# A change to a kernel

A Trainium2 kernel in raw Bass. Each change is traced through the code before it is run; then its result is given, and at the end why.

## The inputs

The reference program's inputs, by name, type and shape:

~~~text
x: float32 [3327, 512]
adj: int32 [3327, 3327]
L0_gnn_w_self: float32 [512, 512]
L0_gnn_w_neigh: float32 [512, 512]
L1_gnn_W: float32 [512, 512]
L1_gnn_a: float32 [256, 1]
L2_gnn_W_lin: float32 [512, 512]
L2_gnn_attn_w: float32 [128]
L3_gnn_W_self: float32 [512, 512]
L3_gnn_b_self: float32 [512]
L3_gnn_W_nb: float32 [512, 512]
L3_gnn_b_nb: float32 [512]
L3_gnn_W_comb: float32 [1024, 512]
L3_gnn_b_comb: float32 [512]
~~~

## The kernel

This version passes the check below. Parts that the changes do not touch are left out, as marked.

~~~python
import concourse.bass as bass
from concourse import mybir
from contextlib import ExitStack
P = 128
N, D = 3327, 512
T = (N + P - 1) // P
NP = T * P
TAIL = N - (T - 1) * P
SPLIT = 120
K = D // P
HALF = NP // 2
CT = 4
CW = CT * P
# ... lines 14 to 20 stand in the diff
BF16 = mybir.dt.bfloat16
# ... lines 22 to 27 stand in the diff
class Chain:
    def __init__(self, eng, sem, per_step=0, step=0):
        self.eng, self.sem, self.at, self.per, self.n = eng, sem, step * per_step, per_step, 0
    def __call__(self, ins):
        self.n += 1
        ins.then_inc(self.sem, 1)
        self.eng.wait_ge(self.sem, self.at + self.n)
    def done(self):
        assert self.n == self.per, (self.n, self.per)
def warm(t):
    return t >= 2
def in_pairs(n, body):
    for t in range(n):
        body(t, t % 2)
def in_fours(n, body):
    for s in range(n):
        body(s, s % 4)
# ... lines 45 to 50 stand in the diff
    def __init__(self, nc, ctx, x, adj, w):
        def sb(name, shape, dt=F32):
            return ctx.enter_context(nc.sbuf_tensor("l0_" + name, shape, dt, side="right"))
        def sem(name):
            return ctx.enter_context(nc.semaphore("l0_" + name))
        self.x, self.adj, self.w = x, adj, w
        self.rows = [sb(f"rows{i}", [P, HALF], I32) for i in range(2)]
        self.x0row = sb("x0row", [P, NP])
        self.w0 = sb("w0", [P, K, D])
        self.w1 = sb("w1", [P, K, D])
        self.avec = sb("avec", [P, D // 2])
        self.nrow = sb("nrow", [P, D])
        self.xin = [sb(f"xin{i}", [P, D]) for i in range(2)]
        self.consts_in, self.x0_in = sem("consts_in"), sem("x0_in")
        self.folds_stored = sem("folds_stored")
        self.rows_in = [sem(f"rows_in{i}") for i in range(2)]
        self.x_in = [sem(f"x_in{i}") for i in range(2)]
    def load(self, sp):
# ... lines 69 to 76 stand in the diff
def weights_block(nc, w, scr, ident, ones, first, done_with):
    with ExitStack() as ctx:
        def sb(name, shape, dt=F32):
            return ctx.enter_context(nc.sbuf_tensor("w_" + name, shape, dt))
        def sem(name):
            done_with.append(nc.alloc_semaphore("w_" + name))
            return done_with[-1]
# ... lines 84 to 100 left out
        loaded, consts, matrix_done, bank_read, chain = (
            sem("loaded"), sem("consts"), sem("matrix_done"), sem("bank_read"), sem("chain"))
# ... lines 103 to 111 left out
        def _(sp):
            def rows(ap):
                return ap.rearrange("(k p) c -> p k c", p=P)
            w_comb = rows(w["L3_gnn_W_comb"])
            for i, n in enumerate(folded):
                sp.dma_start(src[n][:], rows(w[n])).then_inc(mat_in[n], 16)
                sp.dma_start(comb[:, i * K:(i + 1) * K, :], w_comb[:, i * K:(i + 1) * K, :]).then_inc(comb_in[i], 16)
            for n in turned:
                sp.dma_start(src[n][:], rows(w[n])).then_inc(mat_in[n], 16)
            sp.dma_start(wneigh[:], rows(w["L0_gnn_w_neigh"])).then_inc(loaded, 16)
# ... lines 122 to 134 left out
        def _(act):
            tail = (T - 1) * P
            x0_in = w["x"][0:tail, 0:1].rearrange("(t p) a -> p (t a)", p=P)
            with nc.allow_non_contiguous_dma("the first column of x, a row of it to a partition"):
                act.dma_start(x0col[:, 0:T - 1], x0_in).then_inc(x0col_in, 16)
                act.wait_ge(x0col_zero, 1)
                for lo, hi in ((0, SPLIT), (SPLIT, TAIL)):
                    act.dma_start(x0col[lo:hi, T - 1:T], w["x"][tail + lo:tail + hi, 0:1]).then_inc(x0col_in, 16)
            for c in range(NCH):
                w0 = chunk_tiles(c) * P
                act.wait_ge(x0_done, c + 1)
                nc.scalar.copy(first.x0row[:, c * CW:c * CW + w0], px0[c % 2][:, 0:w0]).then_inc(first.x0_in, 1)
        @block.gpsimd
        def _(pool):
# ... lines 149 to 152 left out
            nc.gpsimd.memset(ones[:], 1.0).then_inc(consts, 1)
# ... lines 154 to 212 left out
        def _(dve):
            link = Chain(dve, chain)
# ... lines 215 to 223 left out
            link(nc.vector.reduce_sum(nsum[:], wneigh[:], AX.X))
            for k in range(K):
                last = nc.vector.tensor_scalar(ndiag[:, k, :], ident[:], nsum[:, k:k + 1], None, ALU.mult)
            last.then_inc(diag_ready, 1)
            dve.wait_ge(matrix_done, m + 1)
            nc.vector.tensor_tensor(bias[:], ps[m % 2][:], bcomb[:], ALU.add).then_inc(bank_read, 1)
# ... lines 230 to 232 left out
def layer0_block(nc, x, adj, first, scr, ident, adjT, h, scores, degree, hmean, ones):
    H, d = 4, 128
    with ExitStack() as ctx:
        def sb(name, shape, dt=F32):
            return ctx.enter_context(nc.sbuf_tensor("l0_" + name, shape, dt))
        def pb(name, shape, dt=F32):
            return ctx.enter_context(nc.psum_tensor("l0_" + name, shape, dt))
        def sem(name):
            return ctx.enter_context(nc.semaphore("l0_" + name))
# ... lines 242 to 256 stand in the diff
        mv = sb("mv", [P, 2])
# ... lines 258 to 338 stand in the diff
                if exists(j - 1):
                    late(j - 1, 1 - b)
            skewed(body)
            for b in range(2):
                pool.wait_ge(x1_stored[b], 16 * (T // 2))
# ... lines 344 to 360 stand in the diff
                    pe.wait_ge(xT_ready, t)
                for k in range(K):
                    last = nc.tensor.transpose(p_x[:, k * P:(k + 1) * P], xin[b][:, k * P:(k + 1) * P], ident[:])
                last.then_inc(px_done, 1)
            def project0(t):
                pe.wait_ge(xT_ready, t + 1)
                if not (t == 0):
                    pe.wait_ge(y_read, t)
                for k in range(K):
                    last = nc.tensor.matmul(p_y[:], xT[:, k, :], w0[:, k, :], start=(k == 0), stop=(k == K - 1))
                last.then_inc(y_done, 1)
            def transpose1(t, b):
                pe.wait_ge(x1_ready, t + 1)
                if not (t == 0):
                    pe.wait_ge(x1T_ready, t)
                for k in range(K):
                    last = nc.tensor.transpose(p_x1[:, k * P:(k + 1) * P], x1[b][:, k * P:(k + 1) * P], ident[:])
                last.then_inc(px1_done, 1)
            def project1(t):
                pe.wait_ge(x1T_ready, t + 1)
                if not (t == 0):
                    pe.wait_ge(h_ready, t)
                for k in range(K):
# ... lines 384 to 427 stand in the diff
                    act.wait_ge(y_done, t)
                nc.scalar.copy(xT[:].rearrange("p k c -> p (k c)"), p_x[:]).then_inc(xT_ready, 1)
            def turned1(t):
# ... lines 431 to 437 stand in the diff
            def projected(t):
# ... lines 439 to 446 stand in the diff
                if exists(j - 1):
                    turned1(j - 1)
# ... lines 449 to 456 stand in the diff
                    root(j)
# ... lines 458 to 468 stand in the diff
                if hf == 0 and warm(t):
                    dve.wait_ge(s_ready, t - 1)
# ... lines 471 to 484 stand in the diff
                    nc.vector.memset(rows[hf][96:P, :], 0).then_inc(last_pad, 1)
            def head_scores(t):
                dve.wait_ge(h_ready, t + 1)
                for k in range(2 * H):
                    last = nc.vector.scalar_tensor_tensor(
                        out=prod[:, k * d:(k + 1) * d], in0=h[:, t, k % H, 0:d], scalar=1.0,
                        in1=avec[:, k // H * d:(k // H + 1) * d], op0=ALU.mult, op1=ALU.mult,
                        accum_out=scores[:, bass.ds(t, 1), k])
                last.then_inc(score_done, 1)
                dve.wait_ge(score_done, t + 1)
            def norm(t, b):
                first = t == 0
                link = Chain(dve, chain, 2, t)
                res = x1[b]
                if warm(t):
# ... lines 500 to 502 left out
                nc.vector.scalar_tensor_tensor(out=s[:], in0=degree[:, bass.ds(t, 1)], scalar=1.0, in1=s1[b][:],
                                               op0=ALU.min, op1=ALU.mult).then_inc(s_guarded, 1)
                dve.wait_ge(s_guarded, t + 1)
# ... lines 506 to 508 left out
                nc.vector.scalar_tensor_tensor(out=res[:], in0=nrow[:], scalar=s[:], in1=p_y[:],
                                               op0=ALU.mult, op1=ALU.add).then_inc(y_read, 1)
                dve.wait_ge(y_read, t + 1)
                nc.vector.scalar_tensor_tensor(out=res[:], in0=res[:], scalar=0.0, in1=xin[b][:],
                                               op0=ALU.max, op1=ALU.add).then_inc(res_done, 1)
# ... lines 514 to 516 left out
                link(nc.vector.bn_aggr(mv[:], st[:]))
                nc.vector.tensor_scalar(ve[:], mv[:, 1:2], EPS, None, ALU.add).then_inc(var_ready, 1)
                link.done()
            def scale(t, b):
                res = x1[b]
                dve.wait_ge(std_ready, t + 1)
                nc.vector.reciprocal(rstd[:], sd[:]).then_inc(rstd_ready, 1)
                dve.wait_ge(rstd_ready, t + 1)
                nc.vector.tensor_scalar(x1[b][:], res[:], mv[:, 0:1], rstd[:], ALU.subtract,
                                        ALU.mult).then_inc(x1_ready, 1)
            def body(j, b):
                if exists(j + 2):
                    sums(j + 2, b, 0)
                if exists(j - 2):
                    head_scores(j - 2)
                if exists(j):
                    norm(j, b)
                if exists(j + 2):
                    sums(j + 2, b, 1)
                if exists(j):
# ... lines 537 to 542 stand in the diff
    def __init__(self, nc, ctx, tag, H, x_old, x_new, rho_rows, ident, h, scores, extra, mean):
        self.nc, self.ctx, self.tag, self.H, self.d = nc, ctx, tag, H, D // H
        self.ident, self.h, self.scores, self.extra, self.mean = ident, h, scores, extra, mean
        self.rho_rows = rho_rows
        self.x_in_t = x_old.rearrange("(t p) c -> t p c", p=P)
        self.x_out_t = x_new.rearrange("(t p) c -> t p c", p=P)
        self.parts = [(i, min(P, H * T - i)) for i in range(0, H * T, P)]
        sb, sem = self.sb, self.sem
# ... lines 551 to 553 left out
        self.xin = [sb(f"xin{i}", [P, D]) for i in range(2)]
# ... lines 555 to 559 left out
        (self.smax_ready, self.smax_all_ready, self.args_ready, self.exps_ready, self.rhoT_done,
         self.rhoT_out, self.rho_stored, self.hB_ready, self.chain, self.const_ready) = (
            sem(n) for n in ("smax_ready", "smax_all_ready", "args_ready", "exps_ready", "rhoT_done",
                             "rhoT_out", "rho_stored", "hB_ready", "chain", "const_ready"))
        self.hB0_ready = sem("hB0_ready")
        self.x_in = [sem(f"x_in{i}") for i in range(2)]
# ... lines 566 to 570 left out
    def sb(self, name, shape, dt=F32):
        return self.ctx.enter_context(self.nc.sbuf_tensor(self.tag + name, shape, dt))
    def sem(self, name):
        return self.ctx.enter_context(self.nc.semaphore(self.tag + name))
    def vector_factors(self, dve):
        nc, H, scores = self.nc, self.H, self.scores
        link = Chain(dve, self.chain)
# ... lines 578 to 581 left out
        nc.vector.reduce_max(self.smax[:], sj.rearrange("p t h -> p h t"), AX.X).then_inc(self.smax_ready, 1)
# ... lines 583 to 594 left out
    def tensor_rho(self, pe, bank):
        pe.wait_ge(self.exps_ready, 3)
        flat = self.rho[:].rearrange("p h t -> p (h t)")
        for i, (r0, n) in enumerate(self.parts):
            self.nc.tensor.transpose(bank[0:n, i * P:(i + 1) * P], flat[:, r0:r0 + n],
                                     self.ident[:]).then_inc(self.rhoT_done, 1)
# ... lines 601 to 613 left out
    def pool_top(self, pool):
        pool.wait_ge(self.smax_ready, 1)
        self.nc.gpsimd.partition_all_reduce(self.smax_all[:], self.smax[:], P,
                                            bass.bass_isa.ReduceOp.max).then_inc(self.smax_all_ready, 1)
        pool.wait_ge(self.const_ready, 1)
    def vector_scale(self, dve):
        h = self.h
        self.nc.vector.tensor_tensor(h[:, :, 0, :], h[:, :, 0, :], self.Bj[:, :, 0:1].to_broadcast([P, T, self.d + 1]),
                                     ALU.mult).then_inc(self.hB0_ready, 1)
# ... lines 623 to 665 left out
    def scalar_tile(self, act, n, i=0):
# ... lines 667 to 669 left out
        link = Chain(act, self.act_chain, 4, n)
# ... lines 671 to 696 left out
class Projection2:
    STORED = AT1[-2]
    def __init__(self, nc, ctx, layer1, free_bank, attn_w, w2t, ident, h, scores):
        self.nc, self.layer1, self.ident, self.h, self.scores = nc, layer1, ident, h, scores
        self.H, self.d, self.attn_w, self.w2t, self.x_t = 8, 64, attn_w, w2t, layer1.x_out_t
        def sb(name, shape):
            return ctx.enter_context(nc.sbuf_tensor("p2_" + name, shape, F32))
        def pb(name):
            return ctx.enter_context(nc.psum_tensor("p2_" + name, [P, D], F32))
        def sem(name):
            return ctx.enter_context(nc.semaphore("p2_" + name))
        self.w2, self.avec, self.prod = sb("w2", [P, K, D]), sb("avec", [P, 2 * self.d]), sb("prod", [P, 2 * D])
        self.xin = [sb(f"xin{i}", [P, D]) for i in range(2)]
        self.xT = [sb(f"xT{i}", [P, K, P]) for i in range(2)]
        self.p_x, self.p_h = [free_bank, pb("px1")], [pb("ph0"), pb("ph1")]
        self.consts_in, self.px_done, self.xT_ready, self.h_done, self.h_ready, self.prod_ready, self.score_done = (
            sem(n) for n in ("consts_in", "px_done", "xT_ready", "h_done", "h_ready", "prod_ready", "score_done"))
        self.x_in = [sem(f"x_in{i}") for i in range(2)]
# ... lines 715 to 731 left out
    def tensor(self, pe):
        nc, p_x, p_h, xin, xT = self.nc, self.p_x, self.p_h, self.xin, self.xT
# ... lines 734 to 754 left out
    def vector(self, dve):
        nc, H, d, h, prod = self.nc, self.H, self.d, self.h, self.prod
        nc.vector.memset(h[:, :, :, d:d + 1], 1.0)
        def head_scores(t):
            dve.wait_ge(self.h_ready, t + 1)
            for k in range(2):
                nc.vector.tensor_tensor(prod[:, k * D:(k + 1) * D].rearrange("p (h d) -> p h d", d=d), h[:, t, :, 0:d],
                                        self.avec[:, k * d:(k + 1) * d].unsqueeze(1).to_broadcast([P, H, d]),
                                        ALU.mult).then_inc(self.prod_ready, 1)
            dve.wait_ge(self.prod_ready, 2 * t + 2)
            nc.vector.reduce_sum(self.scores[:, t, 0:2 * H], prod[:].rearrange("p (h d) -> p h d", d=d),
                                 AX.X).then_inc(self.score_done, 1)
            dve.wait_ge(self.score_done, t + 1)
        def copy_h(t, b):
            dve.wait_ge(self.h_done, t + 1)
            nc.vector.tensor_copy(h[:, t, :, 0:d],
                                  self.p_h[b][:].rearrange("p (h d) -> p h d", d=d)).then_inc(self.h_ready, 1)
# ... lines 772 to 785 left out
def attention1_block(nc, scr, ident, adjT, h, h_next, scores, empty, hmean, attn_w):
# ... lines 787 to 789 left out
    with ExitStack() as ctx:
        A = Attention(nc, ctx, "a1_", H, scr["x1"], scr["x2"], scr["rho"], ident, h, scores, empty, hmean)
# ... lines 792 to 798 left out
        w_ready, w_free, att_ready = A.sem("w_ready"), A.sem("w_free"), A.sem("att_ready")
# ... lines 800 to 802 left out
        def _(sp):
            A.sync_rho(sp)
            def chunk(c):
                w = SIZE1[c]
                for head in range(H):
                    if c > 0 or head >= 2:
                        sp.wait_ge(w_ready, T * (H * c + head - 1))
# ... lines 810 to 819 left out
        def _(dve):
# ... lines 821 to 824 left out
            for c in range(NCH):
                w, i0 = SIZE1[c] * P, AT1[c] * P
                for head in range(H):
                    dve.wait_ge(rho_in[head % 2], 32 * c + 16 * (head // 2) + 16)
                    for j in range(T):
                        n = T * (H * c + head) + j
# ... lines 831 to 837 stand in the diff
        def _(pe):
            A.tensor_rho(pe, p_rho)
            for c in range(NCH):
                for head in range(H):
                    bank = acc[head % 2]
                    for j in range(T):
# ... lines 844 to 850 left out
                        pe.wait_ge(w_ready, n + 1)
                        for m, (i0, cnt) in enumerate(banks):
                            for i in range(i0, min(i0 + cnt, SIZE1[c])):
                                last = nc.tensor.matmul(
                                    bank[m][:, (i - i0) * (d + 1):(i - i0 + 1) * (d + 1)],
                                    wgt[n % W][:, i * P:(i + 1) * P], h[:, j, head, :],
                                    start=(j == 0 and i == i0), stop=(j == T - 1), skip_group_check=True)
# ... lines 858 to 885 left out
class Factors2:
    def __init__(self, nc, ctx, H, ident, scores, rho_rows):
        self.nc, self.H, self.ident, self.scores, self.rho_rows = nc, H, ident, scores, rho_rows
        self.parts = [(i, min(P, H * T - i)) for i in range(0, H * T, P)]
        def sb(name, shape):
            return ctx.enter_context(nc.sbuf_tensor("f2_" + name, shape, F32))
        def sem(name):
            return ctx.enter_context(nc.semaphore("f2_" + name))
        self.Bj, self.qj, self.rho = sb("Bj", [P, T, H]), sb("qj", [P, T, H]), sb("rho", [P, H, T])
        self.smax, self.smax_all = sb("smax", [P, H]), sb("smax_all", [P, H])
        self.rows = sb("rows", [P, len(self.parts) * P])
# ... lines 897 to 900 left out
    def vector(self, dve, bank):
        nc, H, scores = self.nc, self.H, self.scores
        sj, si = scores[:, :, H:2 * H], scores[:, :, 0:H]
        nc.vector.reduce_max(self.smax[:], sj.rearrange("p t h -> p h t"), AX.X).then_inc(self.smax_ready, 1)
        dve.wait_ge(self.smax_all_ready, 1)
        top = self.smax_all[:].unsqueeze(1).to_broadcast([P, T, H])
        nc.vector.tensor_tensor(si, si, top, ALU.add).then_inc(self.chain, 1)
        nc.vector.tensor_tensor(sj, sj, top, ALU.subtract).then_inc(self.chain, 1)
        dve.wait_ge(self.chain, 2)
        nc.vector.tensor_scalar(si, si, 1.0 - SLOPE, 60.0, ALU.mult, ALU.min).then_inc(self.args_ready, 1)
# ... lines 911 to 916 left out
    def tensor(self, pe, bank):
        pe.wait_ge(self.exps_ready, 1)
        flat = self.rho[:].rearrange("p h t -> p (h t)")
        for i, (r0, n) in enumerate(self.parts):
            self.nc.tensor.transpose(bank[0:n, i * P:(i + 1) * P], flat[:, r0:r0 + n],
                                     self.ident[:]).then_inc(self.rhoT_done, 1)
# ... lines 923 to 938 left out
def attention2_block(nc, scr, ident, adjT, h, scores, padrow):
    H, d = 8, 64
    HT = T // 2
    FD = HT * P
# ... lines 943 to 946 left out
    with ExitStack() as ctx:
        def sb(name, shape, dt=F32):
            return ctx.enter_context(nc.sbuf_tensor("a2_" + name, shape, dt))
        def sem(name):
            return ctx.enter_context(nc.semaphore("a2_" + name))
# ... lines 952 to 968 left out
        (const_ready, hB0_ready, hB_ready, w_ready, w_used, acc_read, turned_ready, turned_read, link,
         normed_ready, normed_out) = (
            sem(n) for n in ("const_ready", "hB0_ready", "hB_ready", "w_ready", "w_used", "acc_read",
                             "turned_ready", "turned_read", "link", "normed_ready", "normed_out"))
        (r_ready, var_ready, rstd_ready, tile_done, act_link) = (
            sem(n) for n in ("r_ready", "var_ready", "rstd_ready", "tile_done", "act_link"))
        (tail_normed, x_in, tail_link, tail_var, tail_rstd, tail_done, x_out) = (
            sem(n) for n in ("tail_normed", "x_in", "tail_link", "tail_var", "tail_rstd", "tail_done", "x_out"))
# ... lines 977 to 985 left out
        def _(sp):
            F.sync(sp)
            by_head = scr["rho"].rearrange("(h t) p -> h (t p)", h=H)
            for u in range(U):
                half, head = u // H, u % H
                if u >= 2:
                    sp.wait_ge(w_ready, T * (u - 1))
# ... lines 993 to 1001 left out
                if u >= H + 2:
                    sp.dma_start(h[:, HT:T, u - H - 2, 0:d], x2_p[:, HT:T, (u - H - 2) * d:(u - H - 1) * d]).then_inc(x_in, 16)
            for head in (H - 2, H - 1):
                sp.wait_ge(w_used, T * (H + head + 1))
                sp.dma_start(h[:, HT:T, head, 0:d], x2_p[:, HT:T, head * d:(head + 1) * d]).then_inc(x_in, 16)
# ... lines 1007 to 1013 left out
        def _(dve):
# ... lines 1015 to 1017 left out
            nc.vector.tensor_tensor(h[:, :, 0, :], h[:, :, 0, :], F.Bj[:, :, 0:1].to_broadcast([P, T, d + 1]),
                                    ALU.mult).then_inc(hB0_ready, 1)
            def turn(u, k):
# ... lines 1021 to 1026 left out
                if k == 2:
                    half = u // H
                    dve.wait_ge(acc_read, 3 * u + 3)
                    nc.vector.tensor_tensor(rden[:], turned[:, 2, :, 0], padrow[:, half * HT:(half + 1) * HT],
                                            ALU.add).then_inc(link, 1)
                    dve.wait_ge(link, u + 1)
                    nc.vector.reciprocal(rden[:], rden[:]).then_inc(turned_ready, 1)
            for u in range(U):
                half, head = u // H, u % H
                dve.wait_ge(rho_in[u % 2], 16 * (u // 2) + 16)
                for j in range(T):
                    n = T * u + j
                    if n >= W:
# ... lines 1040 to 1046 stand in the diff
                        if j == 12 + 6 * (k % 2):
                            dve.wait_ge(ln_in[k % 2], 32 * (k // 2) + 32)
                            nc.vector.tensor_tensor(xx[k % 2][:], xx[k % 2][:], xa[k % 2][:], ALU.add).then_inc(r_ready, 1)
            for k in range(3):
                turn(U - 1, k)
            dve.wait_ge(x_in, 16 * H)
            for k in range(HT):
                dve.wait_ge(tail_normed, k + 1)
                row = xr[:, k, :]
                nc.vector.tensor_tensor(row.rearrange("p (h d) -> p h d", d=d), h[:, k, :, 0:d], h[:, HT + k, :, 0:d],
                                        ALU.add).then_inc(tail_link, 1)
# ... lines 1058 to 1062 left out
                nc.vector.tensor_scalar(var_b[:, k:k + 1], mv[:, k, 1:2], EPS, None, ALU.add)
                nc.vector.tensor_scalar(nm_b[:, k:k + 1], mv[:, k, 0:1], -1.0, None, ALU.mult).then_inc(tail_var, 1)
        @block.tensor
        def _(pe):
            F.tensor(pe, bank)
            for u in range(U):
                head = u % H
                for j in range(T):
# ... lines 1071 to 1078 left out
                    pe.wait_ge(w_ready, n + 1)
# ... lines 1080 to 1089 left out
        def _(pool):
            F.pool(pool)
            pool.wait_ge(const_ready, 1)
            for k in range(HT):
                pool.wait_ge(var_ready, k + 1)
                nc.gpsimd.tensor_tensor(rstd[:], var[:], mhalf[:], ALU.pow).then_inc(rstd_ready, 1)
# ... lines 1096 to 1099 left out
        def _(act):
# ... lines 1101 to 1108 left out
            def normalise(u):
                half, head = u // H, u % H
# ... lines 1111 to 1124 left out
            def norm(k):
                x = xx[k % 2]
                act.wait_ge(r_ready, k + 1)
                nc.scalar.activation(xa[k % 2][:], x[:], ACT.Copy, accum_out=sm[:]).then_inc(act_link, 1)
# ... lines 1129 to 1152 left out
def layer3_block(nc, out, scr, ident, adjT, degree):
    with ExitStack() as ctx:
        def sem(name):
            return ctx.enter_context(nc.semaphore("l3_" + name))
        x_t = scr["x3"].rearrange("(t p) c -> t p c", p=P)
# ... lines 1158 to 1161 left out
        x_in, z_out, xT_out, xT_in = ([sem(f"{n}{i}") for i in range(2)]
# ... lines 1163 to 1166 left out
        with ExitStack() as c1:
            def sb1(name, shape):
                return c1.enter_context(nc.sbuf_tensor("l3_" + name, shape, F32))
            def pb1(name):
                return [c1.enter_context(nc.psum_tensor(f"l3_{name}{i}", [P, D], F32)) for i in range(2)]
            xin, zt = [sb1(f"xin{i}", [P, D]) for i in range(2)], [sb1(f"zt{i}", [P, D]) for i in range(2)]
# ... lines 1173 to 1229 left out
            def _(act):
                def turned(t, b):
# ... lines 1232 to 1235 left out
                    nc.scalar.copy(xT[b][:].rearrange("p k c -> p (k c)"), p_x[b][:]).then_inc(xT_ready, 1)
                in_pairs(T, turned)
            @block.vector
            def _(dve):
                dve.wait_ge(consts_in, 32)
                def add_bias(t, b):
# ... lines 1242 to 1244 left out
                    nc.vector.tensor_tensor(zt[b][:], p_z[b][:], bias[:], ALU.add).then_inc(z_ready, 1)
                in_pairs(T, add_bias)
        parts = ctx.enter_context(nc.sbuf_tensor("l3_parts", [P, T, 2, D], F32R))
        with c2:
            p_y = [c2.enter_context(nc.psum_tensor(f"l3_py{i}", [P, D], F32)) for i in range(2)]
# ... lines 1250 to 1269 left out
            def _(act):
# ... lines 1271 to 1273 left out
                def high(t, b):
                    act.wait_ge(ymm_done, t + 1)
                    nc.scalar.copy(parts[:, t, 0, :], p_y[b][:]).then_inc(hi_ready, 1)
                in_pairs(T, high)
            @block.vector
            def _(dve):
                def low(t, b):
                    dve.wait_ge(hi_ready, t + 1)
                    nc.vector.tensor_tensor(parts[:, t, 1, :], p_y[b][:], parts[:, t, 0, :].bitcast(F32),
                                            ALU.subtract).then_inc(lo_ready, 1)
                in_pairs(T, low)
        def sb(name, shape, dt=F32):
            return ctx.enter_context(nc.sbuf_tensor("l3_" + name, shape, dt))
        C = 4
        cols = [sb(f"cols{i}", [P, CW], F32R) for i in range(C)]
        xin = [sb(f"xres{i}", [P, D]) for i in range(2)]
        zin = [sb(f"zres{i}", [P, D]) for i in range(2)]
# ... lines 1291 to 1293 left out
        spacer = sb("spacer", [P, 1])
        acc = [[ctx.enter_context(nc.psum_tensor(f"l3_acc{s}_{i}", [P, D], F32)) for i in range(CT)]
               for s in range(2)]
        cols_ready, cols_free, sum_done, chain, acc_read, var_ready, rstd_ready, o_ready, chain0, res_ready = (
            sem("cols_ready"), sem("cols_free"), sem("sum_done"), sem("chain"), sem("acc_read"),
            sem("var_ready"), sem("rstd_ready"), sem("o_ready"), sem("chain0"), sem("res_ready"))
# ... lines 1300 to 1307 stand in the diff
            def load(t, b):
                if warm(t):
                    sp.wait_ge(o_out[b], 8 * (t - b))
                sp.dma_start(xin[b][:], x_t[t]).then_inc(in_[b], 16)
                sp.dma_start(zin[b][:], z_t[t]).then_inc(in_[b], 16)
            def store(t, b):
# ... lines 1314 to 1322 stand in the diff
                load(t, b)
            in_pairs(T, body)
            store(T - 2, 0)
            store(T - 1, 1)
            sp.wait_ge(o_out[0], 16 * (T // 2))
            sp.wait_ge(o_out[1], 16 * (T // 2) + 16)
        @block.scalar
        def _(act):
            act.sem_inc(cols_free, C)
            def group(g, gb):
                w = chunk_tiles(g) * P
                def convert(j, b):
# ... lines 1335 to 1341 stand in the diff
        @block.tensor
        def _(pe):
            def group(g, gb):
                def step(j, b):
                    b = (b + T * gb) % C
                    first, end = j == 0, j == T - 1
                    if first and warm(g):
                        pe.wait_ge(acc_read, CT * (g - 1))
                    pe.wait_ge(cols_ready, T * g + j + 1)
                    for i in range(chunk_tiles(g)):
                        for k in range(2):
                            last = nc.tensor.matmul(acc[gb][i][:], cols[b][:, i * P:(i + 1) * P],
                                                    parts[:, bass.ds(j, 1), k, :].rearrange("p a c -> p (a c)"),
# ... lines 1355 to 1358 left out
                pe.sem_inc(sum_done, 1)
            in_pairs(NCH, group)
        @block.gpsimd
        def _(pool):
            nc.gpsimd.memset(mhalf[:], -0.5).then_inc(const_ready, 1)
            pool.wait_ge(const_ready, 1)
            def root(t, b):
                pool.wait_ge(var_ready, t + 1)
                nc.gpsimd.tensor_tensor(rstd[:], ve[:], mhalf[:], ALU.pow).then_inc(rstd_ready, 1)
            in_pairs(T, root)
        @block.vector
        def _(dve):
# ... lines 1371 to 1373 left out
            def group(g, gb):
                dve.wait_ge(sum_done, g + 1)
                for i in range(chunk_tiles(g)):
                    tile(CT * g + i, i % 2, acc[gb][i])
            def tile(t, b, sums):
                link = Chain(dve, chain, 2, t)
                dve.wait_ge(in_[b], 16 * (t - b) + 32)
                nc.vector.scalar_tensor_tensor(out=zin[b][:], in0=sums[:], scalar=rdeg[:, bass.ds(t, 1)], in1=zin[b][:],
                                               op0=ALU.mult, op1=ALU.add).then_inc(acc_read, 1)
                dve.wait_ge(acc_read, t + 1)
                nc.vector.scalar_tensor_tensor(out=xin[b][:], in0=zin[b][:], scalar=0.0, in1=xin[b][:],
                                               op0=ALU.max, op1=ALU.add).then_inc(res_ready, 1)
# ... lines 1386 to 1389 left out
                nc.vector.tensor_scalar(ve[:], mv[:, 1:2], EPS, None, ALU.add).then_inc(var_ready, 1)
                dve.wait_ge(rstd_ready, t + 1)
                nc.vector.tensor_scalar(zin[b][:], xin[b][:], mv[:, 0:1], rstd[:], ALU.subtract,
                                        ALU.mult).then_inc(o_ready, 1)
# ... lines 1394 to 1396 left out
def build(nc, w, out):
    x, adj = w["x"], w["adj"]
    def dram(name, shape):
        return nc.dram_tensor(name, shape, F32, kind="Internal").ap()
    scr = {"w2t": dram("w2t", [P, K, D]), "fold": dram("fold", [2, P, K, D]),
           "bias": dram("bias_all", [P, D]),
           "x1": dram("x1", [NP, D]), "x2": dram("x2", [NP, D]),
           "x3": dram("x3", [NP, D]), "att": dram("att", [NP, D]), "z": dram("z", [NP, D]), "x3T": dram("x3T", [T, P, K, P]),
           "rho": dram("rho", [8 * T, P])}
    with ExitStack() as ctx:
        def sb(name, shape, dt=F32):
            return ctx.enter_context(nc.sbuf_tensor(name, shape, dt))
        ident = sb("ident", [P, P])
        ones = sb("ones", [P, P])
        inputs0 = ExitStack()
        first = Layer0Inputs(nc, inputs0, x, adj, w)
        done_with = []
        zeroed = nc.alloc_semaphore("pad_zeroed")
        weights_block(nc, w, scr, ident, ones, first, done_with)
# ... lines 1416 to 1422 stand in the diff
            h1 = hbuf[:, 0:T * (D + 4)].rearrange("p (t h d) -> p t h d", t=T, h=4)
            h2 = hbuf[:].rearrange("p (t h d) -> p t h d", t=T, h=8)
            hmean = c2.enter_context(nc.sbuf_tensor("hmean", [P, D], F32))
            layer0_block(nc, x, adj, first, scr, ident, adjT, h1, scores, degree, hmean, ones)
            inputs0.close()
            nc.clear_and_free_semaphores(done_with)
            pad_block(nc, zeroed, padrow, empty, degree, ident)
            attention1_block(nc, scr, ident, adjT, h1, h2, scores, empty, hmean, w["L2_gnn_attn_w"])
            attention2_block(nc, scr, ident, adjT, h2, scores, padrow)
        layer3_block(nc, out, scr, ident, adjT, degree)
def pad_block(nc, zeroed, padrow, empty, degree, ident):
    with ExitStack() as ctx:
        block = ctx.enter_context(nc.Block())
        @block.vector
        def _(dve):
# ... lines 1438 to 1440 left out
            nc.vector.tensor_copy(padrow[:, T - 1:T], ident[:, P - 1:P])
_INS = ['x', 'adj', 'L0_gnn_w_self', 'L0_gnn_w_neigh', 'L1_gnn_W', 'L1_gnn_a', 'L2_gnn_W_lin', 'L2_gnn_attn_w',
# ... lines 1443 to 1458 left out
~~~

## The check

Each version is built for the chip and then run in the instruction-level simulator with its race detector on. The run must end, and the outputs must be finite and agree with the reference within bounds. A version can fail by a data race, a semaphore race, a deadlock, NaN or inf, wrong values, a read of memory that it has not written, or a refusal by the build. The simulator fills memory that was never written with NaN and refuses most reads of bytes that still belong to an earlier tile. The race detector takes semaphore waits and drains, with what follows from them, as order. Queue order serves between TensorE's matmuls and transposes, except in the row-tile case below; on another engine it does not order a compute instruction's write after an earlier compute instruction's read, whatever the distance. It also counts as data races, when nothing orders them, two engines on one PSUM bank and 32-partition quadrant, reads included; two matmuls from different row tiles of one tiling mode into one bank and quadrant; and two Pool instructions in which different Q7 cores both read or both write the same 16 partitions, the cores being counted from each operand's start partition. A wait on an engine's compute instruction covers its earlier compute instructions. Most reads of SBUF or PSUM bytes last written under another tensor's name are refused, padding included.

## Change 1, to the kernel above

~~~diff
--- before.py
+++ after.py
@@ -14,7 +14,6 @@
 NCH = (T + CT - 1) // CT
 SIZE1 = [4, 4, 4, 4, 4, 3, 3]
 AT1 = [sum(SIZE1[:c]) for c in range(len(SIZE1))]
-CH = [(0, 7), (7, 6), (13, 7), (20, 6)]
 SLOPE = 0.2
 EPS = 1e-5
 F32 = mybir.dt.float32
@@ -22,6 +21,7 @@
 F32R = mybir.dt.float32r
 I32 = mybir.dt.int32
 U8 = mybir.dt.uint8
+U16 = mybir.dt.uint16
 ALU = mybir.AluOpType
 ACT = mybir.ActivationFunctionType
 AX = mybir.AxisListType
@@ -45,6 +45,9 @@
 def skewed(body):
     for j in range(-2, T + 1):
         body(j, j % 2)
+def nodes(a, t, lo=0, hi=P):
+    n0 = 2 * P * (t // 2) + t % 2
+    return a[n0 + 2 * lo:min(n0 + 2 * hi - 1, N):2]
 def exists(t):
     return 0 <= t < T
 class Layer0Inputs:
@@ -69,8 +72,8 @@
         for hf in range(2):
             width = HALF if hf == 0 else N - HALF
             sp.dma_start(self.rows[hf][:, 0:width],
-                         self.adj[0:P, hf * HALF:hf * HALF + width]).then_inc(self.rows_in[hf], 16)
-        sp.dma_start(self.xin[0][:], self.x[0:P, :]).then_inc(self.x_in[0], 16)
+                         nodes(self.adj, 0)[:, hf * HALF:hf * HALF + width]).then_inc(self.rows_in[hf], 16)
+        sp.dma_start(self.xin[0][:], nodes(self.x, 0)).then_inc(self.x_in[0], 16)
         sp.dma_start(self.w1[:], self.w["L1_gnn_W"].rearrange("(k p) c -> p k c", p=P)).then_inc(self.consts_in, 16)
         sp.dma_start(self.avec[:], self.w["L1_gnn_a"].rearrange("a b -> (a b)").partition_broadcast(P)
                      ).then_inc(self.consts_in, 16)
@@ -242,15 +245,14 @@
         rows, x0row, w0, w1, avec, nrow, xin = (
             first.rows, first.x0row, first.w0, first.w1, first.avec, first.nrow, first.xin)
         consts_in, x0_in, rows_in, x_in = first.consts_in, first.x0_in, first.rows_in, first.x_in
-        rows_bf = [sb(f"rows_bf{i}", [P, HALF], BF16) for i in range(2)]
-        identb = sb("identb", [P, P], BF16)
+        rows8 = [sb(f"rows8_{i}", [P, NP], U8) for i in range(2)]
         xT = sb("xT", [P, K, P])
         x1 = [sb(f"x1{i}", [P, D]) for i in range(2)]
         x1T = sb("x1T", [P, K, P])
-        hsum = hmean
-        s4 = [sb(f"s4_{i}", [P, 4]) for i in range(2)]
+        xs, xsum = sb("xs", [P, K, T]), sb("xsum", [P, K])
+        s2 = [sb(f"s2_{i}", [P, 2]) for i in range(2)]
         deg2 = [sb(f"deg2_{i}", [P, 2]) for i in range(2)]
-        s2, s1 = sb("s2", [P, 2]), [sb(f"s1_{i}", [P, 1]) for i in range(2)]
+        s1 = [sb(f"s1_{i}", [P, 1]) for i in range(2)]
         s = sb("s_i", [P, 1])
         st = sb("st", [P, 6])
         spacer = sb("spacer", [P, 1])
@@ -258,81 +260,70 @@
         ve = sb("ve", [P, 1])
         sd = sb("sd", [P, 1])
         rstd = sb("rstd", [P, 1])
-        tp = [pb(f"tp{i}", [P, 1024], BF16) for i in range(2)]
         p_x, p_y, p_x1, p_h = pb("px", [P, D]), pb("py", [P, D]), pb("px1", [P, D]), pb("ph", [P, D])
-        prod = pb("prod", [P, 2 * D])
+        prod = pb("prod", [P, 4 * D])
         sum_done, score_done = sem("sum_done"), sem("score_done")
         pads_zero, last_pad = sem("pads_zero"), sem("last_pad")
-        ident_ready, chain = sem("ident_ready"), sem("chain")
-        conv_done, tp_done, cols_ready = sem("conv_done"), sem("tp_done"), sem("cols_ready")
+        chain = sem("chain")
+        conv_done, cols_in = sem("conv_done"), [sem(f"cols_in{i}") for i in range(2)]
         px_done, xT_ready, y_done = sem("px_done"), sem("xT_ready"), sem("y_done")
         s_ready, y_read, res_done, var_ready, std_ready, x1_ready = (
             sem("s_ready"), sem("y_read"), sem("res_done"), sem("var_ready"), sem("std_ready"), sem("x1_ready"))
-        deg_chain, s_guarded = sem("deg_chain"), sem("s_guarded")
+        s_guarded = sem("s_guarded")
         px1_done, x1T_ready, h_done, h_ready = sem("px1_done"), sem("x1T_ready"), sem("h_done"), sem("h_ready")
         rows_free = [sem(f"rows_free{i}") for i in range(2)]
         x1_stored = [sem(f"x1_stored{i}") for i in range(2)]
-        hsum_done, hmean_done, rstd_ready = sem("hsum_done"), sem("hmean_done"), sem("rstd_ready")
-        adj_t = adj[0:(T - 1) * P, :].rearrange("(t p) c -> t p c", p=P)
-        x_t = x[0:(T - 1) * P, :].rearrange("(t p) c -> t p c", p=P)
+        xsum_ready, hmean_done, rstd_ready = sem("xsum_ready"), sem("hmean_done"), sem("rstd_ready")
+        ones_set = sem("ones_set")
         x1_t = scr["x1"].rearrange("(t p) c -> t p c", p=P)
-        tail = (T - 1) * P
+        cols16 = adjT[:].rearrange("p b i two -> p b (i two)").bitcast(U16)
         block = ctx.enter_context(nc.Block())
         @block.sync
         def _(sp):
             def body(t, b):
-                edge = t == T - 1
                 if t == 0:
                     return
                 for hf in range(2):
-                    if hf == 1 and not (t < 2):
+                    if hf == 1 and t >= 2:
                         features(t - 1, 1 - b)
                     width = HALF if hf == 0 else N - HALF
                     at = slice(hf * HALF, hf * HALF + width)
                     sp.wait_ge(rows_free[hf], 2 * t)
-                    if edge:
+                    if t == T - 1:
                         sp.wait_ge(last_pad, hf + 1)
                         for lo, hi in ((0, SPLIT), (SPLIT, TAIL)):
                             sp.dma_start(rows[hf][lo:hi, 0:width],
-                                         adj[tail + lo:tail + hi, at]).then_inc(rows_in[hf], 16)
+                                         nodes(adj, t, lo, hi)[:, at]).then_inc(rows_in[hf], 16)
                     else:
-                        sp.dma_start(rows[hf][:, 0:width], adj_t[t, :, at]).then_inc(rows_in[hf], 16)
+                        sp.dma_start(rows[hf][:, 0:width], nodes(adj, t)[:, at]).then_inc(rows_in[hf], 16)
             def features(t, b):
                 if warm(t):
                     sp.wait_ge(res_done, t - 1)
                 if t == T - 1:
                     sp.wait_ge(last_pad, 3)
                     for lo, hi in ((0, SPLIT), (SPLIT, TAIL)):
-                        sp.dma_start(xin[b][lo:hi, :], x[tail + lo:tail + hi, :]).then_inc(x_in[b], 16)
+                        sp.dma_start(xin[b][lo:hi, :], nodes(x, t, lo, hi)).then_inc(x_in[b], 16)
                 else:
-                    sp.dma_start(xin[b][:], x_t[t]).then_inc(x_in[b], 16)
+                    sp.dma_start(xin[b][:], nodes(x, t)).then_inc(x_in[b], 16)
             in_pairs(T, body)
             features(T - 1, 1)
         @block.gpsimd
         def _(pool):
             nc.gpsimd.memset(rows[1][:, HALF - 1:HALF], 0).then_inc(pads_zero, 1)
             pool.wait_ge(first.folds_stored, 4 * 16)
-            nc.gpsimd.memset(h[:, :, :, d:d + 1], 1.0)
-            nc.gpsimd.memset(hsum[:], 0.0).then_inc(hsum_done, 1)
+            nc.gpsimd.memset(h[:, :, :, d:d + 1], 1.0).then_inc(ones_set, 1)
             def late(t, b):
                 pool.wait_ge(x1_ready, t + 1)
                 pool.dma_start(x1_t[t], x1[b][:]).then_inc(x1_stored[b], 16)
-                pool.wait_ge(h_ready, t + 1)
-                pool.wait_ge(hsum_done, t + 1)
-                nc.gpsimd.tensor_tensor(hsum[:].rearrange("p (h d) -> p h d", d=d), h[:, t, :, 0:d],
-                                        hsum[:].rearrange("p (h d) -> p h d", d=d), ALU.add).then_inc(hsum_done, 1)
             def degrees(t, b):
-                link = Chain(pool, deg_chain, 1, t)
-                pool.wait_ge(sum_done, 4 * t + 4)
-                link(nc.gpsimd.tensor_tensor(s2[:], s4[b][:, 0:2], s4[b][:, 2:4], ALU.add))
+                pool.wait_ge(sum_done, 2 * t + 2)
                 if warm(t):
                     pool.wait_ge(y_read, t - 1)
-                nc.gpsimd.tensor_tensor(s1[b][:], s2[:, 0:1], s2[:, 1:2], ALU.add)
+                nc.gpsimd.tensor_tensor(s1[b][:], s2[b][:, 0:1], s2[b][:, 1:2], ALU.add)
                 pool.wait_ge(conv_done, 2 * t + 2)
                 nc.gpsimd.tensor_tensor(degree[:, bass.ds(t, 1)], deg2[b][:, 0:1], deg2[b][:, 1:2],
                                         ALU.add).then_inc(s_ready, 1)
                 pool.wait_ge(s_ready, t + 1)
-                link.done()
             def body(j, b):
                 if exists(j + 1):
                     degrees(j + 1, 1 - b)
@@ -344,17 +335,6 @@
         @block.tensor
         def _(pe):
             pe.wait_ge(consts_in, 32)
-            pe.wait_ge(ident_ready, 1)
-            def columns(t, hf):
-                pe.wait_ge(conv_done, 2 * t + hf + 1)
-                for c in (2 * hf, 2 * hf + 1):
-                    if c >= 2 or not (t == 0):
-                        pe.wait_ge(cols_ready, 4 * t + c - 1)
-                    for i in range(CH[c][1]):
-                        o = (CH[c][0] + i) * P - hf * HALF
-                        last = nc.tensor.transpose(tp[c % 2][:, i * P:(i + 1) * P],
-                                                   rows_bf[hf][:, o:o + P], identb[:])
-                    last.then_inc(tp_done, 1)
             def transpose0(t, b):
                 pe.wait_ge(x_in[b], 8 * (t - b) + 16 + (16 if t == T - 1 else 0))
                 if not (t == 0):
@@ -384,44 +364,40 @@
                     last = nc.tensor.matmul(p_h[:], x1T[:, k, :], w1[:, k, :], start=(k == 0), stop=(k == K - 1))
                 last.then_inc(h_done, 1)
             def body(j, b):
-                if exists(j + 1):
-                    columns(j + 1, 0)
                 if exists(j):
                     project0(j)
                 if exists(j - 1):
                     transpose1(j - 1, 1 - b)
                 if exists(j + 1):
-                    columns(j + 1, 1)
                     transpose0(j + 1, 1 - b)
                 if exists(j - 1):
                     project1(j - 1)
             skewed(body)
-            pe.wait_ge(hsum_done, T + 1)
-            nc.tensor.matmul(p_y[:], ones[:], hsum[:], start=True, stop=True).then_inc(hmean_done, 1)
+            pe.wait_ge(xsum_ready, 1)
+            for k in range(K):
+                last = nc.tensor.matmul(p_y[:], xsum[:, k:k + 1].to_broadcast([P, P]), w1[:, k, :],
+                                        start=(k == 0), stop=(k == K - 1))
+            last.then_inc(hmean_done, 1)
         @block.scalar
         def _(act):
             def convert(t, b, hf):
                 edge = 16 if t == T - 1 else 0
                 act.wait_ge(rows_in[hf], 16 * t + 16 + edge)
-                if not (t == 0):
-                    act.wait_ge(tp_done, 4 * (t - 1) + 2 * (hf + 1))
-                elif hf == 0:
+                if warm(t):
+                    act.wait_ge(cols_in[b], 8 * (t - b))
+                elif t == 0 and hf == 0:
                     act.wait_ge(pads_zero, 1)
                 if hf == 0 and warm(t):
                     act.wait_ge(s_ready, t - 1)
-                nc.scalar.activation(rows_bf[hf][:], rows[hf][:], ACT.Copy,
+                nc.scalar.activation(rows8[b][:, hf * HALF:(hf + 1) * HALF], rows[hf][:], ACT.Copy,
                                      accum_out=deg2[b][:, hf:hf + 1]).then_inc(conv_done, 1)
             def release(t, hf):
                 act.wait_ge(conv_done, 2 * t + hf + 1)
                 act.sem_inc(rows_free[hf], 1)
-            def columns(t, hf):
-                if t == 0 and hf == 0:
+            def columns(t, b):
+                if t == 0:
                     act.wait_ge(first.folds_stored, 4 * 16)
-                for c in (2 * hf, 2 * hf + 1):
-                    act.wait_ge(tp_done, 4 * t + c + 1)
-                    j0, n = CH[c]
-                    nc.scalar.copy(adjT[:, j0:j0 + n, bass.ds(t * P, P)],
-                                   tp[c % 2][:, 0:n * P].rearrange("p (n c) -> p n c", c=P)).then_inc(cols_ready, 1)
+                act.dma_start_transpose(cols16[:, :, t * P:(t + 1) * P], rows8[b][:].bitcast(U16)).then_inc(cols_in[b], 16)
             def turned0(t):
                 act.wait_ge(px_done, t + 1)
                 if not (t == 0):
@@ -431,7 +407,10 @@
                 act.wait_ge(px1_done, t + 1)
                 if not (t == 0):
                     act.wait_ge(h_done, t)
-                nc.scalar.copy(x1T[:].rearrange("p k c -> p (k c)"), p_x1[:]).then_inc(x1T_ready, 1)
+                for k in range(K):
+                    last = nc.scalar.activation(x1T[:, k, :], p_x1[:, k * P:(k + 1) * P], ACT.Copy,
+                                                accum_out=xs[:, k, t:t + 1])
+                last.then_inc(x1T_ready, 1)
             def root(t):
                 act.wait_ge(var_ready, t + 1)
                 nc.scalar.activation(sd[:], ve[:], ACT.Sqrt).then_inc(std_ready, 1)
@@ -439,8 +418,6 @@
                 act.wait_ge(h_done, t + 1)
                 nc.scalar.copy(h[:, t, :, 0:d], p_h[:].rearrange("p (h d) -> p h d", d=d)).then_inc(h_ready, 1)
             def body(j, b):
-                if exists(j + 1):
-                    columns(j + 1, 0)
                 if exists(j + 2):
                     convert(j + 2, b, 0)
                     release(j + 2, 0)
@@ -449,8 +426,7 @@
                 if exists(j + 2):
                     convert(j + 2, b, 1)
                     release(j + 2, 1)
-                if exists(j + 1):
-                    columns(j + 1, 1)
+                    columns(j + 2, b)
                 if exists(j + 1):
                     turned0(j + 1)
                 if exists(j):
@@ -458,11 +434,12 @@
                 if exists(j - 1):
                     projected(j - 1)
             skewed(body)
+            for b in range(2):
+                act.wait_ge(cols_in[b], 16 * (T // 2))
             act.wait_ge(hmean_done, 1)
             nc.scalar.mul(hmean[:], p_y[:], 1.0 / N)
         @block.vector
         def _(dve):
-            nc.vector.tensor_copy(identb[:], ident[:]).then_inc(ident_ready, 1)
             def sums(t, b, hf):
                 edge = 16 if t == T - 1 else 0
                 dve.wait_ge(rows_in[hf], 16 * t + 16 + edge)
@@ -471,14 +448,12 @@
                 if t == 0:
                     dve.wait_ge(pads_zero, 1)
                     dve.wait_ge(x0_in, NCH)
-                for k in range(2):
-                    if k == 1:
-                        dve.wait_ge(sum_done, 4 * t + 2 * hf + 1)
-                    nc.vector.scalar_tensor_tensor(
-                        out=prod[:, 0:HALF // 2], in0=rows[hf][:, k * HALF // 2:(k + 1) * HALF // 2], scalar=1.0,
-                        in1=x0row[:, (2 * hf + k) * HALF // 2:(2 * hf + k + 1) * HALF // 2],
-                        op0=ALU.mult, op1=ALU.mult, accum_out=s4[b][:, 2 * hf + k:2 * hf + k + 1]).then_inc(sum_done, 1)
-                dve.wait_ge(sum_done, 4 * t + 2 * hf + 2)
+                if t > 0 or hf > 0:
+                    dve.wait_ge(sum_done, 2 * t + hf)
+                nc.vector.scalar_tensor_tensor(
+                    out=prod[:, 0:HALF], in0=rows[hf][:], scalar=1.0, in1=x0row[:, hf * HALF:(hf + 1) * HALF],
+                    op0=ALU.mult, op1=ALU.mult, accum_out=s2[b][:, hf:hf + 1]).then_inc(sum_done, 1)
+                dve.wait_ge(sum_done, 2 * t + hf + 1)
                 dve.sem_inc(rows_free[hf], 1)
                 if t == T - 2:
                     dve.wait_ge(conv_done, 2 * t + hf + 1)
@@ -537,6 +512,9 @@
                     scale(j, b)
                 if j == T - 3:
                     nc.vector.memset(xin[1][96:P, :], 0.0).then_inc(last_pad, 1)
+                if j == T - 1:
+                    dve.wait_ge(x1T_ready, T)
+                    nc.vector.reduce_sum(xsum[:], xs[:], AX.X).then_inc(xsum_ready, 1)
             skewed(body)
             head_scores(T - 1)
 class Attention:
@@ -831,7 +809,7 @@
                         dve.wait_ge(w_free, n + 1)
                         nc.vector.scalar_tensor_tensor(
                             out=wgt[n % W][:, 0:w], in0=rho_b[head % 2][:, 0:w], scalar=A.qj[:, j, head:head + 1],
-                            in1=adjT[:, j, i0:i0 + w], op0=ALU.max, op1=ALU.mult).then_inc(w_ready, 1)
+                            in1=adjT[:, j // 2, i0:i0 + w, j % 2], op0=ALU.max, op1=ALU.mult).then_inc(w_ready, 1)
             dve.wait_ge(w_free, W + T * H * NCH)
             P2.vector(dve)
         @block.tensor
@@ -1040,7 +1018,7 @@
                         dve.wait_ge(w_used, n - W + 1)
                     nc.vector.scalar_tensor_tensor(
                         out=wgt[:, n % W, :], in0=rho_b[u % 2][:], scalar=F.qj[:, j, head:head + 1],
-                        in1=adjT[:, j, half * FD:(half + 1) * FD], op0=ALU.max, op1=ALU.mult).then_inc(w_ready, 1)
+                        in1=adjT[:, j // 2, half * FD:(half + 1) * FD, j % 2], op0=ALU.max, op1=ALU.mult).then_inc(w_ready, 1)
                     if u >= 1 and j in (4, 6, 8):
                         turn(u - 1, (j - 4) // 2)
                     for k in first_half_tiles(u):
@@ -1300,8 +1278,6 @@
         const_ready = sem("const_ready")
         in_ = [sem(f"in{i}") for i in range(2)]
         o_out = [sem(f"o_out{i}") for i in range(2)]
-        out_t = out[0:(T - 1) * P, :].rearrange("(t p) c -> t p c", p=P)
-        tail = (T - 1) * P
         block = ctx.enter_context(nc.Block())
         @block.sync
         def _(sp):
@@ -1314,9 +1290,9 @@
                 sp.wait_ge(o_ready, t + 1)
                 if t == T - 1:
                     for lo, hi in ((0, SPLIT), (SPLIT, TAIL)):
-                        sp.dma_start(out[tail + lo:tail + hi, :], zin[b][lo:hi, :]).then_inc(o_out[b], 16)
+                        sp.dma_start(nodes(out, t, lo, hi), zin[b][lo:hi, :]).then_inc(o_out[b], 16)
                 else:
-                    sp.dma_start(out_t[t], zin[b][:]).then_inc(o_out[b], 16)
+                    sp.dma_start(nodes(out, t), zin[b][:]).then_inc(o_out[b], 16)
             def body(t, b):
                 if warm(t):
                     store(t - 2, b)
@@ -1335,7 +1311,7 @@
                     b = (b + T * gb) % C
                     act.wait_ge(cols_free, T * g + j + 1)
                     nc.scalar.copy(cols[b][:, 0:w],
-                                   adjT[:, bass.ds(j, 1), bass.ds(CW * g, w)].rearrange("p a c -> p (a c)")
+                                   adjT[:, j // 2, CW * g:CW * g + w, j % 2]
                                    ).then_inc(cols_ready, 1)
                 in_fours(T, convert)
             in_pairs(NCH, group)
@@ -1416,7 +1392,7 @@
         degree = sb("degree", [P, T])
         padrow = sb("padrow", [P, T])
         empty = sb("empty", [P, T])
-        adjT = sb("adjT", [P, T, NP], U8)
+        adjT = sb("adjT", [P, T // 2, NP, 2], U8)
         with ExitStack() as c2:
             hbuf = c2.enter_context(nc.sbuf_tensor("hbuf", [P, T * (D + 8)], F32))
             scores = c2.enter_context(nc.sbuf_tensor("scores", [P, T, 16], F32))
~~~

### Trace

1. The diff, hunk by hunk.
 - Constants: `CH` goes, `U16` comes. T=26, NP=3328, HALF=1664, TAIL=127, NCH=7.
 - `nodes`: rows of stride 2 for tile t.
 - `Layer0Inputs.load`: tile 0 of adj and x through `nodes`.
 - Layer 0 buffers: `rows8` (U8, two of [P, NP]) replaces `rows_bf`; `identb`, `s4` and the single `s2` go; `xs`, `xsum` and a two-slot `s2` come.
 - PSUM: `tp` goes and `prod` grows to 4·D. Semaphores `cols_in`, `xsum_ready` and `ones_set` are new; `ident_ready`, `deg_chain`, `tp_done`, `cols_ready`, `hsum_done` go.
 - SP: loads through `nodes`. Pool: `hsum` work and one add in `degrees` go.
 - PE: the adjacency transposes go; the mean becomes `xsum` times `w1`. ACT: convert into `rows8`, then a DMA transpose; `turned1` in four parts with accumulators.
 - DVE: one sum per half; a reduction of `xs` at j=T-1.
 - adjT becomes [P, 13, 3328, 2]; three readers are reindexed; the stores of `out` use `nodes`.

2. Does `nodes` cover every row once? Tile 0: 0, 2, …, 254; tile 1: 1, …, 255. Tile 12: n0=1536. Tile 24: n0=3072, stop min(3327, 3327), so 3072 to 3326, 128 rows. Tile 25: n0=3073; lo=0, hi=120 gives 3073 to 3311, 120 rows; lo=120, hi=127 gives 3313 to 3325, 7 rows. The missing node 3327 is tile 25, partition 127, which is still the pad that `padrow` marks through `ident[:, P-1:P]`. Covered.

3. Does the transpose deliver the matching column order? `rows8[b][:].bitcast(U16)` is [128, 1664]; word m holds columns 2m and 2m+1. With m=128·blk+p, `cols16[p, blk, t*P+r]` holds columns 256·blk+2p and +1 of row r of tile t. `nodes` puts node 256·blk+2p+two at tile 2·blk+two, partition p. The readers use `adjT[:, j // 2, ..., j % 2]`, so source tile j agrees. Destination index i is t·128+p, the order of x1, scores, rho rows and degree. `x0row` remains in natural order, as do the columns of `rows`. `nodes(out, t)` undoes the order. The values agree.

4. Is the DMA transpose legal? It is issued from ACT, writes SBUF, has a 2-byte element and 128 partitions, all as the Trainium skill's DMA page demands. The offset t·256 bytes is a multiple of 32, and the block step of 6656 bytes is 208·32. The base of adjT follows two 512-byte tensors and three 104-byte tensors; if the allocator rounds to 32 it is 1408, which is aligned. That rounding is not visible. Only one queue transposes, so the corruption between two streams does not arise. The partition stays in dim 0 on both sides.

5. Is `rows8` read before it is complete, or overwritten while read? `release(j + 2, 1)` does `act.wait_ge(conv_done, 2 * t + hf + 1)`, so 2t+2, before `columns(j + 2, b)`. Reuse: convert(2) waits `cols_in[0]` for 16, convert(3) waits `cols_in[1]` for 16, convert(25) waits 8·24=192, the sum of 12 earlier transposes of parity 1. One transfer per semaphore is in flight, so a partial count cannot be filled by another. The end waits 16·13=208 on both. Closed.

6. Who writes every byte of `rows8`? The two halves of 1664 columns come from full `rows[hf][:]`. Column 3327 is the memset of `rows[1][:, HALF - 1:HALF]`, with `pads_zero` waited on ACT at t=0. Partition 127 of tile 25 comes from `memset(rows[hf][96:P, :], 0)`, after which 127 rows are loaded behind `last_pad`. The wait before that memset uses `conv_done`, whose two increments per tile are unchanged. All written.

7. Is adjT's space free at the first transpose? At t=0 `act.wait_ge(first.folds_stored, 4 * 16)` stands before it. The layer-0 writes before that wait are `rows8[0]`, inside the old `rows_bf` bytes, and `deg2`; DVE's `s2` has no such wait. `deg2` shifts by about 192 bytes. Where the weights block keeps its stored folds is left out, so nothing is charged to this.

8. Space: PSUM is `p_x`, `p_y`, `p_x1`, `p_h` at one bank each and `prod` at 4·512 fp32, four banks; eight in all. SBUF left: 1024+384+86528+54080+1664+2048=145728. Layer 0 adds 6656+2048+4096+2048+416, and the small tensors, each rounded to 32, under 500: about 161490. Right side: 13312+13312+8192+8192+1024+2048+4096=50176. The total is about 211670 against about 212800. It fits by roughly 1.2 KB.

9. The sums: `sum_done` now rises twice per tile. Tile 0: 1, 2; tile 12: 25, 26; tile 25: 51, 52. The waits `2 * t + hf`, `2 * t + hf + 1` and Pool's `2 * t + 2` match. The output `prod[:, 0:HALF]` is 6656 bytes of DVE fp32 in its own four banks. Head scores write the same banks from DVE, and each group ends with a wait on its own semaphore, so the writes are ordered. `s2[b]` reuse: `dve.wait_ge(s_ready, t - 1)` follows Pool's read two tiles back. `s1[b]` is held by `y_read`. The removed Pool chain link had only the removed add to order. Closed.

10. `ones_set` has no waiter: does the ones column stay ordered? Within layer 0, h is read only in `0:d`, and ACT writes only `0:d`; the bytes are disjoint from column d. The readers of column d come in a later block, and Pool's later `s_ready` increments, which DVE waits for, cover the memset. Closed.

11. `turned1`: four activations write `x1T[:, k, :]` and `xs[:, k, t:t+1]`, each its own column. `x1T_ready` on the last covers the earlier ones. `h_done` t protects the old x1T, and PE waits for `x1T_ready` before refilling `p_x1`. Over 26 tiles all 104 columns of `xs` are written.

12. Can DVE's wait for `x1T_ready` at 26 in trip j=25 lock? `scale(25)` precedes it and raises `x1_ready` to 26. PE at j=26 transposes tile 25 after `x1T_ready` 25 from ACT at j=25; ACT at j=26 turns it after `h_done` 25, which PE supplies at j=25. None needs DVE's later head scores. It resolves.

13. The mean: `xsum` [P, 4] is the feature sum, `xsum[:, k:k+1].to_broadcast([P, P])` is a stationary operand of 128 columns with step 0, and the product over k gives the sum of h on all 128 partitions. The pad row of x1 is the norm of zeros times nonzero scale, so zero. `xsum_ready` follows the last DVE read of `p_y`, so the PSUM write is ordered; ACT waits `hmean_done`. The Trainium skill's TensorE page puts zero inside the permitted column steps for the fast weight path and states no bar for fp32.

14. Later readers: `adjT[:, j // 2, i0:i0 + w, j % 2]` is [P, w] with byte step 2, legal for one-byte data on DVE and ACT. `j` and `g` are Python integers. Shapes match `wgt` and `cols[b][:, 0:w]`. Any other use of `CH` or adjT in left-out lines cannot be settled.

15. Weighing: no printed line breaks an order, count or shape. The riskiest new access is the DMA transpose from `rows8` into adjT: its source is closed by the `conv_done` wait in `release`, its reuse by `act.wait_ge(cols_in[b], 8 * (t - b))`, its end by the wait for 208. What remains is a possible build refusal of the transpose's form or alignment, and unseen placement of the folds. A pass is forecast.

Verdict before the run: it passes the check (chance of passing: 77 in 100).

### Result

The version passed the check.

## Why change 1 passed

A near version failed with a semaphore race:

~~~text
SemaphoreRace: Activation (I-1380) waits for semaphore $132 l0_cols_in >= 16, which can be met by Activation (I-1366) (incremented it to 16) and also by Activation (I-1375) (incremented it to 32): on hardware the wait may pass after either.
~~~

From that version to this one:

~~~diff
--- before.py
+++ after.py
@@ -266,5 +266,5 @@
         pads_zero, last_pad = sem("pads_zero"), sem("last_pad")
         chain = sem("chain")
-        conv_done, cols_in = sem("conv_done"), sem("cols_in")
+        conv_done, cols_in = sem("conv_done"), [sem(f"cols_in{i}") for i in range(2)]
         px_done, xT_ready, y_done = sem("px_done"), sem("xT_ready"), sem("y_done")
         s_ready, y_read, res_done, var_ready, std_ready, x1_ready = (
@@ -385,5 +385,5 @@
                 act.wait_ge(rows_in[hf], 16 * t + 16 + edge)
                 if warm(t):
-                    act.wait_ge(cols_in, 16 * (t - 1))
+                    act.wait_ge(cols_in[b], 8 * (t - b))
                 elif t == 0 and hf == 0:
                     act.wait_ge(pads_zero, 1)
@@ -398,5 +398,5 @@
                 if t == 0:
                     act.wait_ge(first.folds_stored, 4 * 16)
-                act.dma_start_transpose(cols16[:, :, t * P:(t + 1) * P], rows8[b][:].bitcast(U16)).then_inc(cols_in, 16)
+                act.dma_start_transpose(cols16[:, :, t * P:(t + 1) * P], rows8[b][:].bitcast(U16)).then_inc(cols_in[b], 16)
             def turned0(t):
                 act.wait_ge(px_done, t + 1)
@@ -435,5 +435,6 @@
                     projected(j - 1)
             skewed(body)
-            act.wait_ge(cols_in, 16 * T)
+            for b in range(2):
+                act.wait_ge(cols_in[b], 16 * (T // 2))
             act.wait_ge(hmean_done, 1)
             nc.scalar.mul(hmean[:], p_y[:], 1.0 / N)
~~~

The risky spot is the reuse of `rows8[b]`, which a DMA transpose reads while ACT moves on. In the near version every transpose raised one `cols_in` by 16. `convert` for tile 2 waited for 16·(2−1)=16, with the transposes of tiles 0 and 1 both issued and no wait on `cols_in` between them. The message names that `>= 16` wait and two meeting increments, to 16 and to 32; likely these are tiles 0 and 1.

The rule comes from the message and from the Trainium skill's DMA page: when two DMAs in flight share a semaphore, the later one's early engine completions can fill the count of a wait that counts only the earlier one, and a semaphore for each in-flight slot prevents that. The wait could then pass while tile 0's transpose still reads `rows8[0]`.

Here `cols_in[b]` belongs to one slot. Tile 2's transpose follows `convert(2)`, which already did `act.wait_ge(cols_in[b], 8 * (t - b))`, that is 16. So only tile 0 can meet that wait. Tile 3 waits for 16 on the other semaphore; tile 25 waits for 192, the 12 earlier odd tiles. The end waits for 16·13=208 on each. The transpose starts after `conv_done` reaches 2t+2, so both halves are written. The pass is the simulator's; a chip run is not run.

The trace in hindsight. Step 5 decided it: it saw that one transfer per semaphore is in flight, so "a partial count cannot be filled by another", which is the fault of the near version.

Step 13 is false where it says the page "states no bar for fp32" on the fast weight path: that path's constraints read "Full 128-col weight, non-fp32". The verdict does not lean on it.

Step 4 rested on assumed rounding of the base of `adjT`, step 7 on left-out placement of the folds, and step 8 on the same rounding for the small tensors. The result settles that the build took the transpose, the zero-step operand and the space, and that the checker found no race at the folds.

To carry over. When a change puts DMAs from two alternating buffers in flight, check for each reuse wait whether the same semaphore can be raised by another DMA that the wait does not count and whose increment is ordered after neither the wait nor the increments it counts; if so, a semaphore of its own for each buffer removes the race.
